# A change to a kernel

A Trainium2 kernel in raw Bass. Each change is traced through the code before it is run; then its result is given, and at the end why.

## The inputs

The reference program's inputs, by name, type and shape:

~~~text
x: float32 [6250, 128]
src: int32 [106250]
dst: int32 [106250]
edge_type_4: int32 [106250]
edge_weight: float32 [106250]
L0_gnn_W: float32 [128, 128]
L0_gnn_b: float32 [128]
L1_gnn_W1: float32 [4, 256, 128]
L1_gnn_b1: float32 [4, 128]
L1_gnn_W2: float32 [4, 128, 128]
L1_gnn_b2: float32 [4, 128]
L1_gnn_W_ih: float32 [384, 128]
L1_gnn_W_hh: float32 [384, 128]
L1_gnn_b_ih: float32 [384]
L1_gnn_b_hh: float32 [384]
~~~

## The kernel

This version passes the check below. Parts that the changes do not touch are left out, as marked.

~~~python
from contextlib import ExitStack
import numpy as np
import concourse.bass as bass
from concourse import mybir
from concourse.alu_op_type import AluOpType as ALU
F32 = mybir.dt.float32
BF16 = mybir.dt.bfloat16
I32 = mybir.dt.int32
ACT = mybir.ActivationFunctionType
AX = mybir.AxisListType.X
P = 128
WIN = 32
GT = 4
PR = 2
GP = GT // PR
NG = 4
UT = GT * NG
CW = 125
LAG = 4
FAR = 1.0e6
EPS = 1e-5
def gnn_program(nc, x, src, dst, etype, eweight, W0, b0, W1, b1, W2, b2, Wih, Whh, bih, bhh, out,
                force_general=False):
    N, D = x.shape
    E = src.shape[0]
    T = W1.shape[0]
    KEYS = WIN * T
    NCH = N // CW
    NTILE = -(-E // P)
    NB = -(-NTILE // UT)
    NT = NB * UT
    NBLK = 4
    PB = NT // PR // NBLK
    NCOL = NT + UT
    NW = -(-N // WIN)
# ... lines 36 to 41 stand in the diff
    p_tab = nc.dram_tensor("p_tab", [N, T * D], F32).ap()
    q_tab = nc.dram_tensor("q_tab", [NPAD, T * D], F32).ap()
    h_tab = nc.dram_tensor("h_tab", [NCH * P, CW], F32).ap()
    c_tab = nc.dram_tensor("c_tab", [NCH * T, CW], F32).ap()
    base_tab = nc.dram_tensor("base_tab", [NT // PR], I32).ap()
    p_rows = p_tab.rearrange("n (t d) -> (n t) d", t=T)
    q_rows = q_tab.rearrange("n (t d) -> (n t) d", t=T)
    with ExitStack() as ctx:
        def sb(name, shape, dt=F32):
            return ctx.enter_context(nc.sbuf_tensor(name, shape, dt))
        def sem(name):
            return ctx.enter_context(nc.semaphore(name))
        xs = sb("xs", [P, NCH, D])
        accs = sb("accs", [P, NPAD * T])
        acc0 = accs[:, 0:NPAD]
        cnt = accs[0:T, NPAD:2 * NPAD]
        A0 = 2 * NPAD
        def tmp(n, dt=F32):
# ... lines 60 to 68 stand in the diff
        w_t = sb("w_t", [P, NCOL])
        src_t = sb("src_t", [P, NCOL], I32)
        src4_t = sb("src4_t", [P, NCOL], I32)
        base_row = sb("base_row", [1, NT // PR], I32)
        base_f = sb("base_f", [PB, NBLK])
# ... lines 74 to 80 stand in the diff
        ones = sb("ones", [P, P])
        iota = sb("iota", [P, KEYS])
        w0t = sb("w0t", [P, D])
        w1a = sb("w1a", [P, T, D])
        w1b = sb("w1b", [P, T, D])
        w2 = sb("w2", [P, T, D])
        b2s = sb("b2s", [T, D])
        wih = sb("wih", [P, 3, D])
        whh = sb("whh", [P, 3, D])
        brow = sb("brow", [1, (1 + T) * D])
        b0r = sb("b0r", [P, D])
        b1r = sb("b1r", [P, T * D])
        bg_raw = sb("bg_raw", [6, D])
        bg = sb("bg", [P, 6])
        brz = sb("brz", [P, 2])
        G = sb("G", [P, NG, GT, D])
        rowno = sb("rowno", [P, 2, UT], I32)
        hot = sb("hot", [P, NG, GT, KEYS])
        hotT = sb("hotT", [P, 2, GT * P])
        rows = sb("rows", [P, 2, GT, D])
        qwin = sb("qwin", [P, NG, GP, D])
# ... lines 102 to 117 stand in the diff
        stf = st[:, :, :].rearrange("p a b -> p (a b)")
        gru = stf[:, 0:5 * CW].rearrange("p (a b) -> p a b", a=5)
# ... lines 120 to 129 stand in the diff
        class Steps:
            def __init__(self, key, names, ahead=1):
                self.sem, self.names, self.m, self.ahead = s[key], names.split(), len(names.split()), ahead
            def start(self, eng):
                eng.sem_inc(self.sem, self.ahead * self.m)
            def at(self, name, c, back=0):
                return c * self.m + ((self.ahead - back) * self.m + self.names.index(name) + 1)
            def wait(self, eng, name, c, back=0):
# ... lines 138 to 152 stand in the diff
        n_pair_last = E // (PR * P) - (NBLK - 1) * PB
        n_tail = E % (PR * P)
        assert 0 < n_tail and n_pair_last == PB - 1
        def bcast(ap, n):
# ... lines 157 to 180 stand in the diff
            eng.wait_ge(s["baseout"], 16)
            eng.dma_start(base_row[:, :], base_tab.rearrange("(a n) -> a n", a=1)).then_inc(s["basein"], 16)
            eng.wait_ge(s["qpad"], 1)
            half = (NPAD - N) // 2
            eng.dma_start(q_tab[N:N + half, :], zrows[0:half, :]).then_inc(s["mid_st"], 16)
            eng.dma_start(q_tab[N + half:NPAD, :], zrows[0:NPAD - N - half, :]).then_inc(s["upd_st"], 16)
        def act_prologue(eng):
            eng.wait_ge(s["const"], 5)
            def ld(to, ap):
                eng.dma_start(to, ap).then_inc(s["wload"], 16)
            ld(w_raw[:, 0, :], W0)
            ld(w_raw[:, 1:4, :], Wih.rearrange("(k p) d -> p k d", k=3))
            ld(w_raw[:, 4:7, :], Whh.rearrange("(k p) d -> p k d", k=3))
            ld(brow[:, 0:D], b0.rearrange("(a d) -> a d", a=1))
            ld(brow[:, D:], b1.rearrange("(a t) d -> a (t d)", a=1))
            ld(bg_raw[0:3, :], bih.rearrange("(k d) -> k d", k=3))
            ld(bg_raw[3:6, :], bhh.rearrange("(k d) -> k d", k=3))
            ld(w1a[:, :, :], W1[:, 0:D, :].rearrange("t f g -> f t g"))
# ... lines 199 to 204 stand in the diff
            eng.activation(whh[:, :, :].rearrange("p k d -> p (k d)"), pb[1][:, 0:3 * D], ACT.Copy)
            eng.activation(bg[:, :], pb[1][:, 384:390], ACT.Copy)
            eng.activation(b1r[:, :], pb[3][:, :], ACT.Copy)
            eng.activation(b0r[:, :], pb[2][:, 0:D], ACT.Copy).then_inc(s["sets"], 1)
        def act_edges(eng):
            for n, to in enumerate((src_t, rel_t, typ_t, w_t, src4_t, key_t)):
                eng.wait_ge(s["preT"], n + 1)
                b = 4 + 2 * (n % 2)
                half = NT // 2
                for k in range(2):
                    ins = eng.activation(
                        to[:, k * half:(k + 1) * half].rearrange("e (g p r) -> e g r p", g=NBLK // 2, r=PR),
                        pb[b + k][:, 0:half].rearrange("e (g r p) -> e g r p", g=NBLK // 2, r=PR), ACT.Copy)
                ins.then_inc(s["preC"], 1)
            eng.wait_ge(s["preC"], 6)
            eng.activation(src_t[:, NT:], src_t[:, 0:UT], ACT.Copy)
# ... lines 221 to 227 stand in the diff
                eng.transpose(pb[1][:, k * D:(k + 1) * D], w_raw[:, 4 + k, :], ident[:, :])
            eng.transpose(pb[1][:, 384:390], bg_raw[:, :], ident[0:6, 0:6])
# ... lines 230 to 239 stand in the diff
                b = 4 + 2 * (n % 2)
                for k in range(NBLK * PR):
                    c = k * PB % (NT // 2)
                    ins = eng.transpose(pb[b + 2 * k // (NBLK * PR)][:, c:c + PB],
                                        a[:, k // PR, k % PR * P:(k % PR + 1) * P], ident[0:PB, 0:PB])
                ins.then_inc(s["preT"], 1)
        def pool_prologue(eng):
            L = NBLK - 1
            eng.memset(dst_i[:, L, :], int(FAR)).then_inc(s["pads"], 1)
            eng.memset(src_i[:, L, :], 0).then_inc(s["pads"], 1)
            eng.memset(typ_i[:, L, :], 0).then_inc(s["pads"], 1)
            eng.memset(w_a[:, L, :], 0.0).then_inc(s["pads"], 1)
            eng.memset(ones[:, :], 1.0).then_inc(s["const"], 1)
            eng.wait_ge(s["const"], 1)
            eng.affine_select(out=ident[:, :], in_=ones[:, :], compare_op=ALU.is_equal, fill=0.0, base=0,
                              pattern=[[-1, P]], channel_multiplier=1).then_inc(s["const"], 1)
            eng.iota(iota[:, :], [[1, KEYS]], base=0, channel_multiplier=0,
                     allow_small_or_imprecise_dtypes=True).then_inc(s["const"], 1)
            eng.iota(tile_no[:, :], [[PR * PB, NBLK]], base=0, channel_multiplier=PR,
                     allow_small_or_imprecise_dtypes=True).then_inc(s["const"], 1)
# ... lines 260 to 418 stand in the diff
                    step(j, n, q, w, NG - q if last else NG)
                    if c is not None:
                        chunk(c, j * (UT // PR), q)
            def alone(c, pairs):
                for k in range(NG):
                    chunk(c, pairs, k)
            if general:
                with eng.Fori(0, NW) as w:
                    if sweep_start:
                        sweep_start(w * NB, w)
                    with eng.Fori(0, NB - 1) as j:
                        body(j, w * NB + j, w)
                    body(NB - 1, w * NB + (NB - 1), w, last=True)
                    if sweep_end:
                        sweep_end(w)
                with eng.Fori(0, NCH) as c:
# ... lines 435 to 445 left out
        class Group:
            def __init__(self, j, n, q, ahead=0):
# ... lines 448 to 452 left out
                turn = 1 if q + ahead < NG else 2
# ... lines 454 to 457 left out
        def pairs_in(eng, key, g, back=0, p=0):
            eng.wait_ge(s[key], g.pair + (RING * GP - back * GP + p))
        def bases(eng, j, w, first=0, many=UT // PR):
            if w is not None:
                return [w * WIN] * many
            _, v = nc.values_load_multi_w_load_instructions(
                base_row[0:1, bass.ds(j * (UT // PR) + first, many)], engines=[eng.engine], min_val=0, max_val=LASTB,
                skip_runtime_bounds_check_because="they were clamped to this range")
            return v
        def first_rownos(eng, layer_no, table, ev):
            eng.tensor_copy(rowno[:, layer_no, :], table[:, 0:UT]).then_inc(s[ev], NG)
        def next_rownos(eng, layer_no, table, ev, g):
            eng.tensor_copy(rowno[:, layer_no, g.slot * GT:(g.slot + 1) * GT],
                            table[:, bass.ds(g.col + UT, GT)]).then_inc(s[ev], 1)
        def sums_in(eng, key, pairs):
            eng.wait_ge(s[key], pairs + RING * GP)
        def l0_pool(eng, general):
            def sweep_end(w):
                eng.wait_ge(s["out0"], (w + 1) * (NB * NG) + RING)
                apart(eng)
                for k in s_g0:
                    eng.dma_reset(range(k.num, k.num + 1))
# ... lines 480 to 486 stand in the diff
                apart(eng)
                for t in range(GT):
                    k = g.slot * GT + t
                    eng.indirect_dma_start(G[:, g.slot, t, :], None, t0_tab,
                                           bass.IndirectOffsetOnAxis(rowno[:, 0, k:k + 1], 0)).then_inc(s_g0[g.slot], 16)
            layer(eng, general, step, lambda c, pairs, k: None, sweep_end=sweep_end)
        def l0_dve(eng, general):
            eng.sem_inc(s["hot0"], RING)
            eng.sem_inc(s["acc0"], RING * GP)
# ... lines 496 to 504 stand in the diff
                eng.tensor_tensor(typehot[:, g.slot], mid(iota[:, 0:T], GT), bcast(typ_t[:, cols], T), ALU.is_equal)
                eng.tensor_tensor(nodehot[:, g.slot], mid(iota[:, 0:WIN], GT), bcast(rel_t[:, cols], WIN),
                                  ALU.is_equal).then_inc(s["dv0"], 1)
                eng.wait_ge(s["dv0"], g.gi + 1)
                eng.tensor_tensor(nodew[:, g.slot], nodehot[:, g.slot], bcast(w_t[:, cols], WIN),
                                  ALU.mult).then_inc(s["hot0"], 1)
            AHEAD = 2
            base = {}
            def step(j, n, q, w, left):
# ... lines 514 to 518 left out
                eng.wait_ge(*grp("out0", g))
                next_rownos(eng, 0, src_t, "idx0", g)
                o = pb[g.two]
                for p in range(GP):
# ... lines 523 to 525 left out
                    eng.tensor_tensor(a, o[:, p * WIN:(p + 1) * WIN], a, ALU.add)
                    a = cnt[:, bass.ds(b, WIN)]
                    eng.tensor_tensor(a, o[0:T, 256 + p * WIN:256 + (p + 1) * WIN], a, ALU.add).then_inc(s["acc0"], 1)
# ... lines 529 to 531 left out
            def sweep_end(w):
                eng.wait_ge(s["hot0"], (w + 1) * (NB * NG) + RING)
                eng.tensor_scalar(rel_t[:, :], rel_t[:, :], float(-WIN), None, ALU.add).then_inc(s["shift"], 1)
                eng.wait_ge(s["shift"], w + 1)
            def chunk(c, pairs, k):
                xc = xs[0:CW, bass.ds(c, 1), :].rearrange("p a d -> p (a d)")
                if k == 0:
                    MP.wait(eng, "sumsT", c)
                    MA.wait(eng, "x1", c, 1)
                    MD.done(eng.tensor_tensor(x1s, pb[6][0:CW, 0:D], xc, ALU.add))
# ... lines 542 to 548 stand in the diff
            layer(eng, general, step, chunk, sweep_start, sweep_end)
            MA.wait(eng, "cnt", NCH - 1)
            MD.wait(eng, "q", NCH - 1)
            eng.memset(accs[:, 0:A0], 0.0).then_inc(s["zeroed"], 1)
        def l0_act(eng, general):
            MA.start(eng)
            def chunk(c, pairs, k):
                cols = bass.ds(c * CW, CW)
                if k == 0:
                    sums_in(eng, "acc0", pairs)
                    eng.wait_ge(s["mid_st"], c * 64 + 16)
                    MP.wait(eng, "sumsT", c, 1)
                    MA.done(eng.activation(st[:, 0, 0:CW], acc0[:, cols], ACT.Copy))
                    MA.done(eng.activation(g_cnt[:, :], cnt[:, cols], ACT.Copy))
# ... lines 563 to 569 stand in the diff
                if k == 2:
                    MP.wait(eng, "pq", c)
                    MA.done(eng.activation(st[0:CW, 1, :], pb[7][0:CW, :], ACT.Copy))
            layer(eng, general, lambda *a: None, chunk)
        def l0_pe(eng, general):
            eng.sem_inc(s["out0"], RING)
            MP.start(eng)
            eng.wait_ge(s["t0_done"], 2 * NH + 2)
            def step(j, n, q, w, left):
                g = Group(j, n, q)
                eng.wait_ge(*grp("hot0", g))
                eng.wait_ge(s_g0[g.slot], g.gathered)
                pairs_in(eng, "acc0", g, back=1)
                o = pb[g.two]
                for t in range(GT):
                    p = t // PR
                    eng.matmul(o[:, p * WIN:(p + 1) * WIN], G[:, g.slot, t, :], nodew[:, g.slot, t, :],
                               start=t % PR == 0, stop=t % PR == PR - 1)
                for t in range(GT):
                    p = t // PR
                    ins = eng.matmul(o[0:T, 256 + p * WIN:256 + (p + 1) * WIN], typehot[:, g.slot, t, :],
                                     nodehot[:, g.slot, t, :], start=t % PR == 0, stop=t % PR == PR - 1)
                ins.then_inc(s["out0"], 1)
            def sweep_end(w):
                eng.wait_ge(s["swept0"], w + 1)
            def chunk(c, pairs, k):
                if k == 0:
                    MA.wait(eng, "sums", c)
                    MD.wait(eng, "x1", c, 1)
                    MP.done(eng.transpose(pb[6][0:CW, 0:D], st[:, 0, 0:CW], ident[:, :]))
                if k == 1:
                    MD.wait(eng, "h", c)
                    MA.wait(eng, "hT", c, 1)
                    MP.done(eng.transpose(pb[6][:, 256:256 + CW], st[0:CW, 0, P:2 * P], ident[0:CW, 0:CW]))
                if k == 2:
                    MA.wait(eng, "hT", c)
                    MA.wait(eng, "p", c, 1)
                    MD.wait(eng, "q", c, 1)
# ... lines 608 to 611 left out
        def l0_sp(eng, general):
            def store(to, ap):
                eng.dma_start(to, ap).then_inc(s["mid_st"], 16)
            def chunk(c, pairs, k):
                if k == 0:
                    MA.wait(eng, "cnt", c)
                    store(c_tab[bass.ds(c * T, T), :], g_cnt[:, :])
                if k == 1:
                    MA.wait(eng, "hT", c)
                    store(h_tab[bass.ds(c * P, P), :], h1s[:, :])
                if k == 2:
                    MA.wait(eng, "p", c)
                    store(p_tab[bass.ds(c * CW, CW), :], st[0:CW, 1, :])
                    MD.wait(eng, "q", c)
# ... lines 626 to 628 left out
        def l1_pool(eng, general):
            def sweep_end(w):
                eng.wait_ge(s["out1"], (w + 1) * (NB * NG) + RING)
# ... lines 632 to 635 left out
                eng.sem_inc(s["swept1"], 1)
            eng.wait_ge(s["mid_st"], MID_STORED)
            R = (NW if general else 1) * NB * NG
            eng.wait_ge(s["out0"], R + RING)
            def step(j, n, q, w, left):
                g = Group(j, n, q)
                eng.wait_ge(s["idx1"], g.gi + 1)
                eng.wait_ge(*grp("sum1", g, NG))
                apart(eng)
                for t in range(GT):
                    k = g.slot * GT + t
                    eng.indirect_dma_start(G[:, g.slot, t, :], None, p_rows,
                                           bass.IndirectOffsetOnAxis(rowno[:, 1, k:k + 1], 0)).then_inc(s_g1[g.slot], 16)
            layer(eng, general, step, lambda c, pairs, k: None, sweep_end=sweep_end)
        def l1_sp(eng, general):
            eng.wait_ge(s["mid_st"], MID_STORED)
            eng.wait_ge(s["upd_st"], 16)
            def chunk(c, pairs, k):
                if k == 0:
                    UD.wait(eng, "diff", c, 1)
                    eng.dma_start(h1s[:, :], h_tab[bass.ds(c * P, P), :]).then_inc(s["upd_ld"], 16)
                    eng.dma_start(g_cnt[:, :], c_tab[bass.ds(c * T, T), :]).then_inc(s["upd_ld"], 16)
                if k == NG - 1:
                    UD.wait(eng, "out", c)
                    eng.dma_start(out[bass.ds(c * CW, CW), :], o_st[0:CW, :]).then_inc(s["upd_st"], 16)
# ... lines 661 to 664 left out
            def windows(g, first):
                eng.wait_ge(*grp("exp1", g, NG))
                for p in range(GP):
                    b = base["v"][(g.slot - first) * GP + p]
                    eng.dma_start(qwin[:, g.slot, p, :], q_rows[bass.ds(b * T, KEYS), :]).then_inc(s_q[g.slot], 16)
            def step(j, n, q, w, left):
# ... lines 671 to 681 left out
            eng.wait_ge(s["upd_st"], 16 * NCH + 16)
        def l1_dve(eng, general):
            eng.sem_inc(s["hot1"], RING)
            eng.sem_inc(s["sum1"], RING)
            eng.sem_inc(s["acc1"], RING * GP)
            UD.start(eng)
            first_rownos(eng, 1, src4_t, "idx1")
            eng.wait_ge(s["zeroed"], 2)
            def hots(g):
                eng.wait_ge(*grp("out1", g, NG))
                eng.tensor_tensor(hot[:, g.slot], mid(iota[:, :], GT), bcast(key_t[:, bass.ds(g.col, GT)], KEYS),
                                  ALU.is_equal).then_inc(s["hot1"], 1)
            def total(g):
                eng.wait_ge(*grp("exp1", g))
                eng.wait_ge(s_g1[g.slot], g.gathered)
                eng.wait_ge(*grp("out1", g, 2))
                eng.tensor_tensor(rows[:, g.two], pb[2 + g.two][:, :].rearrange("p (t d) -> p t d", d=D), G[:, g.slot],
                                  ALU.add).then_inc(s["sum1"], 1)
                next_rownos(eng, 1, src4_t, "idx1", g)
            base = {}
            def step(j, n, q, w, left):
# ... lines 703 to 709 left out
                eng.wait_ge(*grp("out1", g))
                for p in range(GP):
                    pairs_in(eng, "acc1", g, p=p)
                    a = accs[:, bass.ds(base["v"][q * GP + p] * T, KEYS)]
                    eng.tensor_tensor(a, pb[4 + g.two][:, p * KEYS:(p + 1) * KEYS], a, ALU.add).then_inc(s["acc1"], 1)
# ... lines 715 to 718 left out
            def sweep_end(w):
                eng.wait_ge(s["hot1"], (w + 1) * (NB * NG) + RING)
                eng.tensor_scalar(key_t[:, :], key_t[:, :], float(-KEYS), None, ALU.add).then_inc(s["shift"], 1)
                eng.wait_ge(s["shift"], w + (1 + NW))
                eng.wait_ge(s["swept1"], w + 1)
# ... lines 724 to 742 left out
        def l1_act(eng, general):
            eng.sem_inc(s["tc1"], RING)
            eng.sem_inc(s["relu1"], RING)
            UA.start(eng)
            eng.activation(tiny[:, 1:2], tiny[:, 0:1], ACT.Sigmoid)
            def hot_copy(g):
                eng.wait_ge(*grp("tr1", g))
                eng.wait_ge(*grp("exp1", g, 2))
                eng.activation(hotT[:, g.two, :], pb[g.two][:, :], ACT.Copy).then_inc(s["tc1"], 1)
            def relu(g):
                eng.wait_ge(*grp("sum1", g))
                eng.activation(rows[:, g.two], rows[:, g.two], ACT.Relu).then_inc(s["relu1"], 1)
            def step(j, n, q, w, left):
# ... lines 756 to 778 left out
        def l1_pe(eng, general):
            for k in ("tr1", "exp1", "out1"):
                eng.sem_inc(s[k], RING)
# ... lines 782 to 784 left out
            MD.wait(eng, "q", NCH - 1)
            MA.wait(eng, "p", NCH - 1)
            def turn(g):
                eng.wait_ge(*grp("hot1", g))
                eng.wait_ge(*grp("tc1", g, 2))
                for t in range(GT):
                    ins = eng.transpose(pb[g.two][:, t * P:(t + 1) * P], hot[:, g.slot, t, :], ident[:, :])
                ins.then_inc(s["tr1"], 1)
            def expand(g):
                eng.wait_ge(*grp("tc1", g))
                eng.wait_ge(s_q[g.slot], g.loaded)
                eng.wait_ge(*grp("sum1", g, 2))
                for t in range(GT):
                    ins = eng.matmul(pb[2 + g.two][:, t * D:(t + 1) * D], hotT[:, g.two, t * P:(t + 1) * P],
                                     qwin[:, g.slot, t // PR, :], start=True, stop=True)
                ins.then_inc(s["exp1"], 1)
            def sums(g):
                eng.wait_ge(*grp("relu1", g))
                pairs_in(eng, "acc1", g, back=1)
                for t in range(GT):
                    p = t // PR
                    ins = eng.matmul(pb[4 + g.two][:, p * KEYS:(p + 1) * KEYS], rows[:, g.two, t, :], hot[:, g.slot, t, :],
                                     start=t % PR == 0, stop=t % PR == PR - 1)
                ins.then_inc(s["out1"], 1)
            def step(j, n, q, w, left):
# ... lines 810 to 843 left out
        def choose(eng, programs):
            eng.wait_ge(s["prep"], 1)
            flag = nc.values_load(flag_i[0:1, 0:1], engines=[eng.engine], min_val=0, max_val=1)
# ... lines 847 to 859 left out
        def _(eng):
            act_prologue(eng)
            act_edges(eng)
            first_act(eng)
            choose(eng, [l0_act, l1_act])
        @block.tensor
        def _(eng):
            pe_prologue(eng)
            pe_edges(eng)
            first_pe(eng)
# ... lines 870 to 876 stand in the diff
        @block.gpsimd
        def _(eng):
            pool_prologue(eng)
            pool_edges(eng)
            choose(eng, [l0_pool, l1_pool])
_INS = ["x", "src", "dst", "edge_type_4", "edge_weight", "L0_gnn_W", "L0_gnn_b", "L1_gnn_W1", "L1_gnn_b1", "L1_gnn_W2",
        "L1_gnn_b2", "L1_gnn_W_ih", "L1_gnn_W_hh", "L1_gnn_b_ih", "L1_gnn_b_hh"]
# ... lines 884 to 896 left out
~~~

## The check

Each version is built for the chip and then run in the instruction-level simulator with its race detector on. The run must end, and the outputs must be finite and agree with the reference within bounds. A version can fail by a data race, a semaphore race, a deadlock, NaN or inf, wrong values, a read of memory that it has not written, or a refusal by the build. The simulator fills memory that was never written with NaN and refuses most reads of bytes that still belong to an earlier tile.

## Change 1, to the kernel above

~~~diff
--- before.py
+++ after.py
@@ -36,6 +36,7 @@
     NPAD = NW * WIN
     LASTB = NPAD - WIN
     PCH = 5
+    NH = NCH // (2 * PCH)
     assert NBLK * PB * PR == NT and PB <= P
     assert D == P and KEYS == P and NCH * CW == N and CW <= P and NCH % (2 * PCH) == 0
     t0_tab = nc.dram_tensor("t0_tab", [N, D], F32).ap()
@@ -60,9 +61,9 @@
             t = accs[0:PB, A0 + n * ECOL:A0 + (n + 1) * ECOL]
             return (t if dt == F32 else t.bitcast(dt)).rearrange("p (g e) -> p g e", g=NBLK)
         ECOL = NBLK * PR * P
-        assert A0 + 11 * ECOL <= NPAD * T
+        assert A0 + 10 * ECOL <= NPAD * T
         dst_i, src_i, typ_i = tmp(0, I32), tmp(1, I32), tmp(2, I32)
-        w_a, dst_a, src_a, typ_a, rel_a, key_a, src4_a, bad_a = (tmp(n) for n in range(3, 11))
+        w_a, src_a, typ_a, rel_a, key_a, src4_a, cap_a = (tmp(n) for n in range(3, 10))
         rel_t = sb("rel_t", [P, NCOL])
         key_t = sb("key_t", [P, NCOL])
         typ_t = sb("typ_t", [P, NCOL])
@@ -74,7 +75,10 @@
         base_i = sb("base_i", [PB, NBLK], I32)
         tile_no = sb("tile_no", [PB, NBLK])
         late = sb("late", [PB, NBLK])
-        badp = sb("badp", [P, 4])
+        top = sb("top", [PB, NBLK])
+        low = sb("low", [PB, NBLK])
+        bad = sb("bad", [PB, 3, NBLK])
+        badp = sb("badp", [P, 2])
         tiny = sb("tiny", [P, 2])
         flag_i = sb("flag_i", [1, 1], I32)
         ident = sb("ident", [P, P])
@@ -102,16 +106,19 @@
         nodehot = sb("nodehot", [P, NG, GT, WIN], BF16)
         nodew = sb("nodew", [P, NG, GT, WIN])
         typehot = sb("typehot", [P, NG, GT, T], BF16)
-        stats = sb("stats", [P, 2 * PCH, 6])
-        mv = sb("mv", [P, 2 * PCH, 2])
-        sd = sb("sd", [P, 2 * PCH])
-        rs = sb("rs", [P, 2 * PCH])
+        stats = sb("stats", [P, 1, 6])
+        mv = sb("mv", [P, 2])
+        sd = sb("sd", [P, 1])
+        rs = sb("rs", [P, 1])
         st = sb("st", [P, 3, T * D])
         h1s = sb("h1s", [P, CW])
         x1s = st[0:CW, 0, 2 * P:3 * P]
         h0t = st[:, :, :].rearrange("p a b -> p (a b)")[:, 0:2 * PCH * P].rearrange("p (a b) -> p a b", a=2)
         w_raw = qwin[:, :, :, :].rearrange("p a b d -> p (a b) d")[:, 0:7, :]
         zrows = rows[:, 0, :, :].rearrange("p t d -> p (t d)")
+        xstats = rows[0:CW, 1, :, :].rearrange("p t d -> p (t d)")[:, 0:NCH * 6].rearrange("p (c k) -> p c k", k=6)
+        shift0, var0, sd0, rs0 = (rows[0:CW, 1, :, :].rearrange("p t d -> p (t d)")[:, (6 + i) * NCH:(7 + i) * NCH]
+                                  for i in range(4))
         h0 = hot[:, :, :, :].rearrange("p a b k -> p (a b k)")
         t0s = G[:, :, :, :].rearrange("p a b k -> p (a b k)")
         g_cnt = sb("g_cnt", [T, CW])
@@ -120,10 +127,10 @@
         o_st = stf[:, 2 * T * D:2 * T * D + D]
         pb = [ctx.enter_context(nc.psum_tensor(f"bank{i}", [P, 512], F32)) for i in range(8)]
         s = {n: sem("s_" + n) for n in (
-            "x0 x1 edges pads const wload wT rows_in sets prep scan flagsum flag preT preC baseout basein fload qpad "
-            "ln_d ln_a ln_p t0_store0 t0_store1 last_t0 zeroed "
-            "t0_done t0_free xcopy dv dv0 wrap idx0 idx1 swept0 swept1 zero hot0 out0 acc0 hot1 tr1 tc1 exp1 sum1 relu1 out1 acc1 shift "
+            "dst_in edges pads const wload wT step sets prep scan flagsum stats0 preT preC baseout basein qpad "
+            "sqrt0 norm0 tr0 copy0 mm0 t0_done t0_store0 t0_store1 zeroed dv0 wrap idx0 idx1 swept0 swept1 zero hot0 out0 acc0 hot1 tr1 tc1 exp1 sum1 relu1 out1 acc1 shift "
             "mid_d mid_a mid_p mid_st upd_d upd_a upd_p upd_ld upd_st").split()}
+        s_x = [sem(f"s_x{i}") for i in range(NH)]
         s_g0 = [sem(f"s_gather0_{q}") for q in range(NG)]
         s_g1 = [sem(f"s_gather1_{q}") for q in range(NG)]
         s_q = [sem(f"s_qwin{q}") for q in range(NG)]
@@ -138,15 +145,12 @@
                 eng.wait_ge(self.sem, self.at(name, c, back))
             def done(self, ins):
                 ins.then_inc(self.sem, 1)
-        MD = Steps("mid_d", "x1 stats mean eps inv newton half rstd two h q")
+        MD = Steps("mid_d", "x1 stats mean eps inv twice half rstd h q")
         MA = Steps("mid_a", "sums cnt x1 sqrt hT p")
         MP = Steps("mid_p", "sumsT hT pq")
         UD = Steps("upd_d", "rh pre diff zdiff new out")
         UA = Steps("upd_a", "agg r z n")
         UP = Steps("upd_p", "agg gates outT")
-        LD = Steps("ln_d", "stats mean eps inv newton half rstd two h")
-        LA = Steps("ln_a", "sqrt hT")
-        LP = Steps("ln_p", "hT t0", 2)
         RING = 4
         def apart(eng):
             eng.nop(nofuse=True)
@@ -157,24 +161,29 @@
             return ap.unsqueeze(2).to_broadcast([ap.shape[0], ap.shape[1], n])
         def mid(ap, n):
             return ap.unsqueeze(1).to_broadcast([ap.shape[0], n, ap.shape[1]])
-        def load_edges(eng, ap, to):
+        def load_edges(eng, ap, to, pads, ev):
             W = PR * P
             cut = (NBLK - 1) * PB * W
-            eng.dma_start(to[:, 0:NBLK - 1, :], ap[0:cut].rearrange("(g p e) -> p g e", p=PB, e=W)).then_inc(s["edges"], 16)
-            eng.wait_ge(s["pads"], 4)
+            eng.dma_start(to[:, 0:NBLK - 1, :], ap[0:cut].rearrange("(g p e) -> p g e", p=PB, e=W)).then_inc(s[ev], 16)
+            eng.wait_ge(s["pads"], pads)
             eng.dma_start(to[0:n_pair_last, NBLK - 1, :],
-                          ap[cut:cut + n_pair_last * W].rearrange("(p e) -> p e", e=W)).then_inc(s["edges"], 16)
+                          ap[cut:cut + n_pair_last * W].rearrange("(p e) -> p e", e=W)).then_inc(s[ev], 16)
             eng.dma_start(to[n_pair_last:PB, NBLK - 1, 0:n_tail],
-                          ap[E - n_tail:E].rearrange("(a e) -> a e", a=1)).then_inc(s["edges"], 16)
-        EDGES_IN = 4 * 3 * 16
+                          ap[E - n_tail:E].rearrange("(a e) -> a e", a=1)).then_inc(s[ev], 16)
+        DST_IN = 3 * 16
+        EDGES_IN = 3 * 3 * 16
         WLOADS = 12 * 16
         def sp_prologue(eng):
-            for ap, to in ((dst, dst_i), (src, src_i), (etype, typ_i), (eweight, w_a)):
-                load_edges(eng, ap, to)
-            half = NCH // 2
-            for i, k in enumerate(("x0", "x1")):
-                eng.dma_start(xs[0:CW, i * half:(i + 1) * half, :],
-                              x[i * half * CW:(i + 1) * half * CW, :].rearrange("(c p) d -> p c d", p=CW)).then_inc(s[k], 16)
+            def load_x(i):
+                m = 2 * PCH
+                eng.dma_start(xs[0:CW, i * m:(i + 1) * m, :],
+                              x[i * m * CW:(i + 1) * m * CW, :].rearrange("(c p) d -> p c d", p=CW)).then_inc(s_x[i], 16)
+            load_edges(eng, dst, dst_i, 1, "dst_in")
+            load_x(0)
+            for n, (ap, to) in enumerate(((src, src_i), (etype, typ_i), (eweight, w_a))):
+                load_edges(eng, ap, to, n + 2, "edges")
+            for i in range(1, NH):
+                load_x(i)
             eng.wait_ge(s["prep"], 4)
             with nc.allow_non_contiguous_dma(reason="one small transposition of the bases"):
                 eng.dma_start(base_tab.rearrange("(g p) -> p g", p=PB), base_i[:, :]).then_inc(s["baseout"], 16)
@@ -199,6 +208,7 @@
             ld(w1b[:, :, :], W1[:, D:2 * D, :].rearrange("t f g -> f t g"))
             ld(w2[:, :, :], W2.rearrange("t f g -> f t g"))
             ld(b2s[:, :], b2)
+            eng.activation(tiny[:, 1:2], tiny[:, 0:1], ACT.Sqrt)
             eng.wait_ge(s["wT"], 1)
             eng.activation(w0t[:, :], pb[0][:, 0:D], ACT.Copy)
             eng.activation(wih[:, :, :].rearrange("p k d -> p (k d)"), pb[0][:, D:4 * D], ACT.Copy)
@@ -221,7 +231,9 @@
             eng.activation(src4_t[:, NT:], src4_t[:, 0:UT], ACT.Copy).then_inc(s["wrap"], 1)
         def pe_prologue(eng):
             eng.wait_ge(s["const"], 3)
-            eng.wait_ge(s["wload"], 11 * 16)
+            eng.wait_ge(s["scan"], 1)
+            eng.matmul(pb[2][:, 256:257], ones[0:PB, :], badp[0:PB, 0:1], start=True, stop=True).then_inc(s["flagsum"], 1)
+            eng.wait_ge(s["wload"], WLOADS)
             for k in range(4):
                 eng.transpose(pb[0][:, k * D:(k + 1) * D], w_raw[:, k, :], ident[:, :])
             for k in range(3):
@@ -230,10 +242,7 @@
             eng.matmul(pb[2][:, 0:D], ones[0:1, :], brow[:, 0:D], start=True, stop=True)
             eng.matmul(pb[3][:, :], ones[0:1, :], brow[:, D:], start=True, stop=True).then_inc(s["wT"], 1)
         def pe_edges(eng):
-            eng.wait_ge(s["scan"], 1)
-            eng.wait_ge(s["sets"], 1)
-            eng.matmul(pb[3][:, 0:1], ones[0:PB, :], badp[0:PB, 3:4], start=True, stop=True).then_inc(s["flagsum"], 1)
-            eng.wait_ge(s["prep"], 5)
+            eng.wait_ge(s["prep"], 6)
             for n, a in enumerate((src_a, rel_a, typ_a, w_a, src4_a, key_a)):
                 if n >= 2:
                     eng.wait_ge(s["preC"], n - 1)
@@ -260,159 +269,165 @@
             eng.memset(tiny[:, 0:1], 1.0).then_inc(s["const"], 1)
             eng.memset(zrows, 0.0).then_inc(s["qpad"], 1)
         def pool_edges(eng):
-            eng.wait_ge(s["edges"], EDGES_IN)
-            eng.tensor_copy(typ_a, typ_i).then_inc(s["dv"], 1)
-            eng.tensor_copy(src_a, src_i).then_inc(s["dv"], 1)
-            eng.tensor_copy(dst_a, dst_i).then_inc(s["dv"], 1)
-            eng.wait_ge(s["dv"], 2)
-            eng.tensor_scalar(src4_a, src_a, float(T), None, ALU.mult).then_inc(s["dv"], 1)
-            eng.wait_ge(s["dv"], 4)
-            eng.tensor_tensor(src4_a, src4_a, typ_a, ALU.add).then_inc(s["dv"], 1)
-            eng.memset(h0, 0.0).then_inc(s["zero"], 1)
             eng.memset(accs[:, 0:A0], 0.0).then_inc(s["zero"], 1)
-        def dve_edges(eng):
+            eng.wait_ge(s["preT"], 6)
+            eng.memset(accs[:, A0:], 0.0).then_inc(s["zeroed"], 1)
+        in_order = [0]
+        def seq(eng, ins):
+            in_order[0] += 1
+            ins.then_inc(s["step"], 1)
+            eng.wait_ge(s["step"], in_order[0])
+        def dve_scan(eng):
             eng.wait_ge(s["const"], 4)
-            eng.wait_ge(s["dv"], 5)
-            p = [0]
-            def seq(ins):
-                p[0] += 1
-                ins.then_inc(s["rows_in"], 1)
-                eng.wait_ge(s["rows_in"], p[0])
-            seq(eng.tensor_scalar(base_f[:, :], dst_a[:, :, 0], float(LASTB), None, ALU.min))
-            seq(eng.tensor_tensor(rel_a, dst_a, bcast(base_f[:, :], PR * P), ALU.subtract))
-            seq(eng.tensor_scalar(bad_a, rel_a, float(WIN) - 0.5, None, ALU.is_gt))
-            seq(eng.scalar_tensor_tensor(bad_a, rel_a, FAR / 2, bad_a, ALU.is_lt, ALU.mult))
-            seq(eng.tensor_reduce(badp[0:PB, 0:1], bad_a, mybir.AxisListType.XY, ALU.max))
-            seq(eng.tensor_scalar(bad_a, rel_a, -0.5, None, ALU.is_lt))
-            seq(eng.tensor_reduce(badp[0:PB, 1:2], bad_a, mybir.AxisListType.XY, ALU.max))
-            seq(eng.tensor_scalar(late[:, :], tile_no[:, :], CW / UT, -float(CW * (LAG - 1)) + 0.25, ALU.mult, ALU.add))
-            seq(eng.tensor_scalar(late[:, :], late[:, :], float(LASTB), None, ALU.min))
-            seq(eng.tensor_tensor(late[:, :], base_f[:, :], late[:, :], ALU.is_lt))
-            seq(eng.tensor_reduce(badp[0:PB, 2:3], late[:, :], AX, ALU.max))
-            seq(eng.tensor_reduce(badp[0:PB, 3:4], badp[0:PB, 0:3], AX, ALU.max))
+            eng.wait_ge(s["dst_in"], DST_IN)
+            eng.tensor_scalar(cap_a, dst_i, float(N - 1), None, ALU.min)
+            eng.tensor_reduce(low[:, :], dst_i, AX, ALU.min)
+            eng.tensor_scalar(late[:, :], tile_no[:, :], CW / UT, -float(CW * (LAG - 1)) + 0.25, ALU.mult, ALU.add)
+            seq(eng, eng.tensor_scalar(base_f[:, :], dst_i[:, :, 0], float(LASTB), None, ALU.min))
+            eng.tensor_reduce(top[:, :], cap_a, AX, ALU.max)
+            seq(eng, eng.tensor_scalar(late[:, :], late[:, :], float(LASTB), None, ALU.min))
+            eng.tensor_tensor(bad[:, 0, :], base_f[:, :], late[:, :], ALU.is_lt)
+            eng.tensor_tensor(bad[:, 1, :], low[:, :], base_f[:, :], ALU.is_lt)
+            seq(eng, eng.tensor_tensor(top[:, :], top[:, :], base_f[:, :], ALU.subtract))
+            seq(eng, eng.tensor_scalar(bad[:, 2, :], top[:, :], float(WIN) - 0.5, None, ALU.is_gt))
             if force_general:
-                seq(eng.tensor_scalar(badp[0:PB, 3:4], badp[0:PB, 3:4], 1.0, None, ALU.add))
-            eng.sem_inc(s["scan"], 1)
+                seq(eng, eng.tensor_scalar(bad[:, 2, :], bad[:, 2, :], 1.0, None, ALU.add))
+            eng.tensor_reduce(badp[0:PB, 0:1], bad[:, :, :], mybir.AxisListType.XY, ALU.max).then_inc(s["scan"], 1)
+        def dve_flag(eng):
             eng.wait_ge(s["flagsum"], 1)
-            seq(eng.tensor_scalar(badp[:, 0:1], pb[3][:, 0:1], 0.5, None, ALU.is_gt))
+            seq(eng, eng.tensor_scalar(badp[:, 0:1], pb[2][:, 256:257], 0.5, None, ALU.is_gt))
             eng.tensor_copy(flag_i[:, :], badp[0:1, 0:1]).then_inc(s["prep"], 1)
             eng.tensor_scalar(badp[:, 1:2], badp[:, 0:1], -1.0, 1.0, ALU.mult, ALU.add).then_inc(s["prep"], 1)
             eng.wait_ge(s["prep"], 2)
             eng.tensor_scalar(base_f[:, :], base_f[:, :], badp[0:PB, 1:2], None, ALU.mult).then_inc(s["prep"], 1)
             eng.wait_ge(s["prep"], 3)
             eng.tensor_copy(base_i[:, :], base_f[:, :]).then_inc(s["prep"], 1)
-            seq(eng.tensor_tensor(rel_a, dst_a, bcast(base_f[:, :], PR * P), ALU.subtract))
+        def dve_edges(eng):
+            eng.wait_ge(s["edges"], EDGES_IN)
+            eng.tensor_copy(src_a, src_i)
+            eng.tensor_copy(typ_a, typ_i)
+            seq(eng, eng.tensor_tensor(rel_a, dst_i, bcast(base_f[:, :], PR * P), ALU.subtract))
+            eng.scalar_tensor_tensor(src4_a, src_a, float(T), typ_a, ALU.mult, ALU.add).then_inc(s["prep"], 1)
             eng.scalar_tensor_tensor(key_a, rel_a, float(T), typ_a, ALU.mult, ALU.add).then_inc(s["prep"], 1)
             eng.wait_ge(s["sets"], 1)
-            eng.tensor_tensor(brz[:, :], bg[:, 0:2], bg[:, 3:5], ALU.add).then_inc(s["sets"], 1)
-        def ln_dve(eng, S, A, c, m, o, get, put):
-            for i in range(m):
-                if i == 0:
-                    apart(eng)
-                ins = eng.bn_stats(stats[0:CW, o + i, :], get(i))
-            S.done(ins)
+            eng.tensor_tensor(brz[:, :], bg[:, 0:2], bg[:, 3:5], ALU.add)
+        def ln_dve(eng, S, A, c, src_rows, to):
+            var, sq, r = mv[0:CW, 1:2], sd[0:CW, :], rs[0:CW, :]
+            apart(eng)
+            S.done(eng.bn_stats(stats[0:CW, 0, :], src_rows))
             S.wait(eng, "stats", c)
             apart(eng)
-            for i in range(m):
-                ins = eng.bn_aggr(mv[0:CW, o + i, :], stats[0:CW, o + i, :])
-            S.done(ins)
+            S.done(eng.bn_aggr(mv[0:CW, :], stats[0:CW, 0, :]))
             S.wait(eng, "mean", c)
-            var, sq, r = mv[0:CW, o:o + m, 1], sd[0:CW, o:o + m], rs[0:CW, o:o + m]
             S.done(eng.tensor_scalar(var, var, EPS, None, ALU.add))
             A.wait(eng, "sqrt", c)
             S.done(eng.reciprocal(r, sq))
             S.wait(eng, "inv", c)
-            S.done(eng.tensor_tensor(r, r, var, ALU.mult))
-            S.wait(eng, "newton", c)
-            S.done(eng.tensor_tensor(sq, r, sq, ALU.add))
+            S.done(eng.scalar_tensor_tensor(sq, r, var, sq, ALU.mult, ALU.add))
+            S.wait(eng, "twice", c)
+            S.done(eng.reciprocal(r, sq))
             S.wait(eng, "half", c)
-            S.done(eng.reciprocal(r, sq))
+            S.done(eng.tensor_scalar(r, r, 2.0, None, ALU.mult))
             S.wait(eng, "rstd", c)
-            S.done(eng.tensor_scalar(r, r, 2.0, None, ALU.mult))
-            S.wait(eng, "two", c)
-            for i in range(m):
-                ins = eng.tensor_scalar(put(i), get(i), mv[0:CW, o + i, 0:1], rs[0:CW, o + i:o + i + 1],
-                                        ALU.subtract, ALU.mult)
-            S.done(ins)
-        def ln_act(eng, S, D_, c, m, o):
+            S.done(eng.tensor_scalar(to, src_rows, mv[0:CW, 0:1], r, ALU.subtract, ALU.mult))
+        def ln_act(eng, S, D_, c):
             D_.wait(eng, "eps", c)
-            S.done(eng.activation(sd[0:CW, o:o + m], mv[0:CW, o:o + m, 1], ACT.Sqrt))
-        NH = NCH // (2 * PCH)
+            S.done(eng.activation(sd[0:CW, :], mv[0:CW, 1:2], ACT.Sqrt))
         HALF = PCH * P
-        def halves(eng, f):
+        def nodes(ap, m=PCH):
+            return ap.rearrange("p (i n) -> p i n", n=P)[:, 0:m, 0:CW]
+        def dve_stats(eng):
+            for c in range(NCH):
+                if c % (2 * PCH) == 0:
+                    eng.wait_ge(s_x[c // (2 * PCH)], 16)
+                ins = eng.bn_stats(xstats[:, c, :], xs[0:CW, c, :])
+            seq(eng, ins)
+            mean_e, m2_e, mean_o, m2_o = (xstats[:, :, i] for i in (1, 2, 4, 5))
+            eng.tensor_tensor(shift0, mean_e, mean_o, ALU.add)
+            eng.tensor_tensor(var0, m2_e, m2_o, ALU.add)
+            seq(eng, eng.tensor_tensor(rs0, mean_e, mean_o, ALU.subtract))
+            seq(eng, eng.scalar_tensor_tensor(rs0, rs0, 0.25, rs0, ALU.mult, ALU.mult))
+            seq(eng, eng.scalar_tensor_tensor(var0, var0, 1.0 / D, rs0, ALU.mult, ALU.add))
+            eng.tensor_scalar(var0, var0, EPS, None, ALU.add).then_inc(s["stats0"], 1)
+            eng.wait_ge(s["sqrt0"], 1)
+            seq(eng, eng.reciprocal(rs0, sd0))
+            seq(eng, eng.tensor_tensor(rs0, rs0, var0, ALU.mult))
+            seq(eng, eng.tensor_tensor(sd0, rs0, sd0, ALU.add))
+            seq(eng, eng.reciprocal(rs0, sd0))
+            eng.scalar_tensor_tensor(shift0, shift0, -1.0, rs0, ALU.mult, ALU.mult).then_inc(s["stats0"], 1)
+            eng.tensor_scalar(sd0, rs0, 2.0, None, ALU.mult).then_inc(s["stats0"], 1)
+        def lagged(eng, first, second):
+            first(0, 0)
+            with eng.Fori(0, NH - 1) as j:
+                first(j, 1)
+                second(j, 0)
+                first(j + 1, 0)
+                second(j, 1)
+            first(NH - 1, 1)
+            second(NH - 1, 0)
+            second(NH - 1, 1)
+        def first_act(eng):
+            eng.wait_ge(s["stats0"], 1)
+            eng.activation(sd0, var0, ACT.Sqrt).then_inc(s["sqrt0"], 1)
+            eng.wait_ge(s["stats0"], 3)
             with eng.Fori(0, NH) as j:
-                f(j)
-        def first_dve(eng):
-            LD.start(eng)
-            eng.sem_inc(s["t0_done"], 2)
-            def body(j):
                 for a in range(2):
                     c = j * 2 + a
-                    hc = lambda i: h0[0:CW, a * HALF + i * P:a * HALF + (i + 1) * P]
-                    eng.wait_ge(s["xcopy"], c + 1)
-                    ln_dve(eng, LD, LA, c, PCH, a * PCH, hc, hc)
-                for a in range(2):
-                    c = j * 2 + a
-                    LP.wait(eng, "t0", c)
-                    eng.wait_ge(s["t0_free"], c + 1)
-                    q = t0s[:, a * HALF:(a + 1) * HALF].rearrange("p (i d) -> p i d", d=D)
-                    eng.tensor_tensor(q[:, 0:4, :], pb[4 + 2 * a][:, :].rearrange("p (i d) -> p i d", d=D),
-                                      mid(b0r[:, :], 4), ALU.add)
-                    eng.tensor_tensor(q[:, 4, :], pb[5 + 2 * a][:, 0:D], b0r[:, :], ALU.add).then_inc(s["t0_done"], 1)
-            halves(eng, body)
-        def first_act(eng):
-            LA.start(eng)
-            eng.activation(tiny[:, 1:2], tiny[:, 0:1], ACT.Sqrt)
-            eng.wait_ge(s["x0"], 16)
-            eng.wait_ge(s["x1"], 16)
-            eng.wait_ge(s["zero"], 1)
-            def body(j):
-                for a in range(2):
-                    c = j * 2 + a
-                    LP.wait(eng, "hT", c, 2)
-                    eng.activation(h0[0:CW, a * HALF:(a + 1) * HALF],
-                                   xs[0:CW, bass.ds(c * PCH, PCH), :].rearrange("p c d -> p (c d)"),
-                                   ACT.Copy).then_inc(s["xcopy"], 1)
-                for a in range(2):
-                    c = j * 2 + a
-                    ln_act(eng, LA, LD, c, PCH, a * PCH)
-                    LP.wait(eng, "hT", c)
-                    LP.wait(eng, "t0", c, 2)
-                    eng.activation(h0t[:, a, 0:512], pb[2 * a][:, :], ACT.Relu)
-                    LA.done(eng.activation(h0t[:, a, 512:HALF], pb[2 * a + 1][:, 0:HALF - 512], ACT.Relu))
-            halves(eng, body)
+                    eng.wait_ge(s["tr0"], c + 1)
+                    for i in range(PCH):
+                        k = bass.ds(c * PCH + i, 1)
+                        ins = eng.activation(h0[0:CW, a * HALF + i * P:a * HALF + (i + 1) * P],
+                                             xs[0:CW, k, :].rearrange("p c d -> p (c d)"), ACT.Relu,
+                                             bias=shift0[:, k], scale=sd0[:, k])
+                    ins.then_inc(s["norm0"], 1)
         def first_pe(eng):
-            LP.start(eng)
+            eng.sem_inc(s["tr0"], 2)
+            eng.sem_inc(s["mm0"], 2)
             eng.wait_ge(s["sets"], 1)
             eng.wait_ge(s["preC"], 6)
-            def body(j):
-                for a in range(2):
-                    c = j * 2 + a
-                    LD.wait(eng, "h", c)
-                    LA.wait(eng, "hT", c, 1)
-                    for i in range(PCH):
-                        ins = eng.transpose(pb[2 * a + i // 4][:, (i % 4) * P:(i % 4 + 1) * P],
-                                            h0[:, a * HALF + i * P:a * HALF + (i + 1) * P], ident[:, :])
-                    LP.done(ins)
-                    LA.wait(eng, "hT", c)
-                    eng.wait_ge(s["t0_done"], c + 1)
-                    for i in range(PCH):
-                        ins = eng.matmul(pb[4 + 2 * a + i // 4][:, (i % 4) * P:(i % 4 + 1) * P],
-                                         h0t[:, a, i * P:(i + 1) * P], w0t[:, :], start=True, stop=True)
-                    LP.done(ins)
-            halves(eng, body)
+            def turn(j, a):
+                c = j * 2 + a
+                eng.wait_ge(s["norm0"], c + 1)
+                eng.wait_ge(s["copy0"], c + 1)
+                for i in range(PCH):
+                    ins = eng.transpose(pb[2 * a + i // 4][:, (i % 4) * P:(i % 4) * P + CW],
+                                        h0[0:CW, a * HALF + i * P:a * HALF + (i + 1) * P], ident[0:CW, 0:CW])
+                ins.then_inc(s["tr0"], 1)
+            def product(j, a):
+                c = j * 2 + a
+                eng.wait_ge(s["copy0"], c + 3)
+                eng.wait_ge(s["t0_done"], c + 1)
+                for i in range(PCH):
+                    ins = eng.matmul(pb[4 + 2 * a + i // 4][0:CW, (i % 4) * P:(i % 4 + 1) * P],
+                                     h0t[:, a, i * P:i * P + CW], w0t[:, :], start=True, stop=True)
+                ins.then_inc(s["mm0"], 1)
+            lagged(eng, turn, product)
+        def first_dve(eng):
+            eng.sem_inc(s["copy0"], 2)
+            eng.sem_inc(s["t0_done"], 2)
+            def copy(j, a):
+                c = j * 2 + a
+                eng.wait_ge(s["tr0"], c + 3)
+                eng.wait_ge(s["mm0"], c + 1)
+                eng.tensor_copy(nodes(h0t[:, a, 0:512], 4), nodes(pb[2 * a][:, :], 4))
+                eng.tensor_copy(h0t[:, a, 512:512 + CW], pb[2 * a + 1][:, 0:CW]).then_inc(s["copy0"], 1)
+            def add_b0(j, a):
+                eng.wait_ge(s["mm0"], j * 2 + (a + 3))
+                eng.wait_ge(s["t0_store%d" % a], j * 16 + 16)
+                q = t0s[0:CW, a * HALF:(a + 1) * HALF].rearrange("p (i d) -> p i d", d=D)
+                eng.tensor_tensor(q[:, 0:4, :], pb[4 + 2 * a][0:CW, :].rearrange("p (i d) -> p i d", d=D),
+                                  mid(b0r[0:CW, :], 4), ALU.add)
+                eng.tensor_tensor(q[:, 4, :], pb[5 + 2 * a][0:CW, 0:D], b0r[0:CW, :], ALU.add).then_inc(s["t0_done"], 1)
+            lagged(eng, copy, add_b0)
         def first_sp(eng):
-            eng.sem_inc(s["t0_free"], 2)
-            def body(j):
+            for a in range(2):
+                eng.sem_inc(s["t0_store%d" % a], 16)
+            with eng.Fori(0, NH) as j:
                 for a in range(2):
                     eng.wait_ge(s["t0_done"], j * 2 + (a + 3))
                     eng.dma_start(t0_tab[bass.ds((j * 2 + a) * (PCH * CW), PCH * CW), :].rearrange("(i p) d -> p i d", p=CW),
                                   t0s[0:CW, a * HALF:(a + 1) * HALF].rearrange("p (i d) -> p i d", d=D)
                                   ).then_inc(s["t0_store%d" % a], 16)
-                for a in range(2):
-                    eng.wait_ge(s["t0_store%d" % a], j * 16 + 16)
-                    eng.sem_inc(s["t0_free"], 1)
-            halves(eng, body)
         def layer(eng, general, step, chunk, sweep_start=None, sweep_end=None):
             def body(j, n, w, last=False, c=None):
                 for q in range(NG):
@@ -480,7 +495,7 @@
                     eng.sem_clear(k)
                 eng.sem_inc(s["swept0"], 1)
             for a in range(2):
-                eng.wait_ge(s["t0_store%d" % a], NH * 16)
+                eng.wait_ge(s["t0_store%d" % a], NH * 16 + 16)
             def step(j, n, q, w, left):
                 g = Group(j, n, q)
                 eng.wait_ge(s["idx0"], g.gi + 1)
@@ -496,9 +511,7 @@
             MD.start(eng)
             eng.wait_ge(s["wrap"], 1)
             first_rownos(eng, 0, src_t, "idx0")
-            eng.wait_ge(s["zero"], 2)
-            eng.wait_ge(s["preT"], 6)
-            eng.memset(accs[:, A0:], 0.0).then_inc(s["zeroed"], 1)
+            eng.wait_ge(s["zero"], 1)
             def hots(g):
                 cols = bass.ds(g.col, GT)
                 eng.wait_ge(*grp("out0", g, NG))
@@ -542,7 +555,7 @@
                     MD.wait(eng, "x1", c)
                 if k == 1:
                     MP.wait(eng, "hT", c, 1)
-                    ln_dve(eng, MD, MA, c, 1, 0, lambda i: x1s, lambda i: st[0:CW, 0, P:2 * P])
+                    ln_dve(eng, MD, MA, c, x1s, st[0:CW, 0, P:2 * P])
                 if k == 2:
                     MP.wait(eng, "pq", c)
                     MD.done(eng.tensor_tensor(st[0:CW, 2, :], pb[5][0:CW, :], b1r[0:CW, :], ALU.add))
@@ -563,7 +576,7 @@
                 if k == 1:
                     MD.wait(eng, "x1", c)
                     MA.done(eng.activation(xs[0:CW, bass.ds(c, 1), :].rearrange("p a d -> p (a d)"), x1s, ACT.Copy))
-                    ln_act(eng, MA, MD, c, 1, 0)
+                    ln_act(eng, MA, MD, c)
                     MP.wait(eng, "hT", c)
                     MP.wait(eng, "pq", c, 1)
                     MA.done(eng.activation(h1s[:, :], pb[6][:, 256:256 + CW], ACT.Relu))
@@ -870,7 +883,10 @@
             choose(eng, [l0_pe, l1_pe])
         @block.vector
         def _(eng):
+            dve_scan(eng)
+            dve_flag(eng)
             dve_edges(eng)
+            dve_stats(eng)
             first_dve(eng)
             eng.wait_ge(s["basein"], 16)
             choose(eng, [l0_dve, l1_dve])
~~~

### Trace

1. The hunks in order.
 - `NH` moves up. The temporaries in `accs` drop from 11 to 10, and `top`, `low`, `bad` and a two-column `badp` appear.
 - `stats`, `mv`, `sd` and `rs` shrink. `xstats`, `shift0`, `var0`, `sd0` and `rs0` live in `rows[0:CW, 1]`.
 - The semaphore list changes, `s_x` is new, and `MD` loses one name.
 - Edge and x loads get separate semaphores and pad counts.
 - The flag sum moves to `pb[2][:, 256:257]` in `pe_prologue`, and `pe_edges` waits for `prep` 6.
 - Pool loses its copies and the `h0` memset, and takes over `accs[:, A0:]`.
 - The DVE scan, flag, edges and statistics are rewritten. The first stage is lagged over `tr0`, `copy0`, `mm0`, `t0_done` and `t0_store`.
 - `l0_pool`, `l0_dve`, `l0_act` and the vector block follow.

2. Do the rows in `rows` fit? T = KEYS/WIN = 4 and ECOL = 1024. The old assertion needs 2*NPAD >= 11264, so NPAD >= 5632, and NCH is a multiple of 10. N = 6250 gives NCH = 50, NPAD = 6272 and NH = 5. N = 7500 would need 120320 B of `accs` and 30720 B of `xs`, which with the printed buffers and six edge tables looks too large. At NCH = 50 the last slice ends at 10*50 = 500 of 512. `zrows` is slot 0, so it is disjoint.

3. Loads and pads. Pool memsets `dst_i`, `src_i`, `typ_i`, `w_a` in that order. The loads wait for pads 1, 2, 3, 4 in the same order. `dst_in` ends at 48 and `edges` at 9*16 = 144, and both waits ask for the total. Each `s_x[i]` carries one DMA. Tmp names: 3 + 7 = 10.

4. `dve_scan`, operand by operand. `cap_a`, `low` and `late` precede the first `seq`, whose wait covers them. `top` and the second `late` precede the second. `bad[:,0]`, `bad[:,1]` and the subtraction precede the third, and `bad[:,2]` precedes the fourth. The reduction then reads three written planes. Padding of 1.0e6 is capped to N-1, so the last tile can at worst raise the flag, which selects the general path.

5. `dve_flag` and `dve_edges`. `prep` goes 1, 2, 3, 4, then `src4_a` 5 and `key_a` 6. `src_a` and `typ_a` are covered by the `seq` on `rel_a`. PE waits for 6, after DVE has waited for `edges`, so `w_a` is in. `brz` has no increment now. The printed waits on `sets` ask only for 1, and later DVE increments cover the layer 1 reader.

6. Could the prologues wait in a ring? `scan` needs only const 4 and `dst_in`. PE then sums and sends `flagsum`, waits for 192 on `wload` (12 loads), and sends `wT`. ACT sends `sets`. DVE reaches `sets` after `flagsum`. `preT` needs `prep` 6, and ACT then reaches `first_act`. No edge leads backwards.

7. The flag's bank. PE writes `pb[2][:, 256:257]`, then later `eng.matmul(pb[2][:, 0:D], ones[0:1, :], ...)`. DVE reads column 256 after `flagsum`. Does anything order that read before the second matmul? `wload` comes from ACT DMAs and says nothing of DVE, so no semaphore does. The bytes are disjoint: columns 0..127 against 256. `start=True` clears written bits, not data, so the sum survives. The Trainium skill's PSUM page says a collision is by bank and quadrant at the same time. Between the two PE writes stand seven 128-wide transposes, the `bg_raw` transpose and the `wload` wait, while DVE's read of one column follows the increment at once. An overlap in time is unlikely, yet it remains unordered by bank.

8. Statistics. `bn_stats` fills six numbers per chunk, and indices 1, 2, 4, 5 are taken as mean and M2 for even and odd elements. The variance is (M2e+M2o)/128 + 0.25*(me-mo)^2, correct if M2 is a sum of squares. Then rs = 1/sd, times var, plus sd gives 2*sqrt, whose reciprocal is half of rstd. `shift0` = -(2*mean)*rstd/2 and `sd0` = rstd. ACT waits for `stats0` 3, covering both. Relu(x*rstd - mean*rstd) is the normalised value after relu, so the later plain copy out of PSUM is right. `xs` reaches ACT through DVE's `s_x` waits.

9. The lagged pipeline. PE runs turn0, turn1, product0, turn2, product1. DVE runs copy0, copy1, add0, copy2, add1.
 - Turn c needs `copy0` >= c+1: c=0 and c=1 pass on the initial 2, and c=2 needs copy0 done.
 - Copy c=2 needs `tr0` 5 and `mm0` 3, product0 having been issued before turn2.
 - Product2 needs `copy0` 5 and `t0_done` 3, and add0 precedes copy2.
 - At the end, c = 9: turn9, product8, product9 against copy9, add8, add9, with `mm0` reaching 12.
 - ACT needs `tr0` >= c+1, so turn c-2 has freed its half of `h0`.
 No cycle appears.

10. Stores. `t0_store` starts at 16. Add at j waits for j*16+16, so at j=1 the first store has landed, and one DMA per semaphore is in flight. Pool's final wait is 5*16+16 = 96, the total. PE's `2 * NH + 2` = 12 is also the total.

11. Shapes and initialisation. Transposes take 125 partitions and write 125 columns. Copies and product read only those columns, and product and add use 0:CW partitions. Removing the zero fill of `h0` therefore leaves no unwritten read. Banks 0, 1 and 3 are free after `sets`, bank 2 after `sets` and `prep` 6, 4 to 7 after `preC` 6.

12. Zeroing. Pool clears `accs[:, A0:]` after `preT` 6, by which point DVE's reads precede `prep` 6 and PE has finished. `zero` 1 covers 0:A0. `zeroed` reaches 2 from Pool and DVE, and layer 1 waits for the total.

13. `ln_dve` issues ten `MD` steps with x1 and q, matching the ten names. "twice" reads r after "inv" and `var` after "eps".

14. Weighing. The riskiest new access is the DVE read of bank 2. It is closed for bytes by the disjoint columns, but for the bank only by the time between the matmuls. The dynamic `[CW,1]` bias and scale are a smaller build risk. Everything else is ordered, so a pass is forecast, with a race on bank 2 as the chief alternative.

Verdict before the run: it passes the check (chance of passing: 66 in 100).

### Result

The version deadlocked.

~~~text
DeadlockException: Deadlock detected!
simulate(): machine quiescent with 65 timeline(s) still parked — deadlock:
  core 0 I-1602: parked on SemWait { wait: SyncWait { sync_type: semaphore, id: 104, ant_name: Some("s_wload"), wait_mode: sem_ge_imm, wait_value: Some(192), wait_reg: None }, receive_overhead_ns: 29 }
  core 0 I-3062: parked on SemWa
~~~

## Trying a fix

The message, cut after its second entry, shows instruction I-1602 parked until `s_wload` reaches 192. That is `eng.wait_ge(s["wload"], WLOADS)` in `pe_prologue`, where the change replaced `11 * 16`. `act_prologue` calls `ld` eleven times: three for `w_raw`, two for `brow`, two for `bg_raw`, then `w1a`, `w1b`, `w2` and `b2s`. Each adds 16, so the count stops at 176; step 6 took twelve. PE never sends `wT`, ACT waits for it before `sets`, and DVE waits for `sets` in `dve_edges`. No printed line adds a twelfth load. A repair must ask for 176. Restoring the literal does so; lowering `WLOADS` itself could weaken a left-out wait that uses the name. No other printed line waits on `wload`.

~~~diff
--- before.py
+++ after.py
@@ -234,5 +234,5 @@
             eng.wait_ge(s["scan"], 1)
             eng.matmul(pb[2][:, 256:257], ones[0:PB, :], badp[0:PB, 0:1], start=True, stop=True).then_inc(s["flagsum"], 1)
-            eng.wait_ge(s["wload"], WLOADS)
+            eng.wait_ge(s["wload"], 11 * 16)
             for k in range(4):
                 eng.transpose(pb[0][:, k * D:(k + 1) * D], w_raw[:, k, :], ident[:, :])
~~~

Eleven loads reach 176, so PE passes, sends `wT`, and `sets` and `preT` follow. All eleven must still land, so no weight is read early. The patch adds no instruction or space. The deadlock hid everything after the prologue: the unordered DVE read of `pb[2]` column 256 beside the later matmul into that bank, the lagged first stage, and any left-out wait for a second `sets` increment. Their counts on printed lines close, so a pass is likelier than not. Chance of passing: 77 in 100.

The patched version failed with a data race.

~~~text
PsumBankConflict: PSUM bank conflict (core 0): PE WRITE(bank2) and the earlier DVE READ(bank2) both use PSUM bank 2, partitions 0-31, and nothing orders them: the earlier instruction is DVE instruction #12 and engine PE is only synchronized with DVE instructions through #11. Two engines may not access one 2048-byte PSUM bank within the same 32-partition quadrant at the same time, reads included and whether or not their bytes overlap (here partitions 0-127 on DVE and 0-127 on PE): the bank is one single-ported RAM per partition and the hardware does not arbitrate. On trn2 the NEFF runs to completion and NRT reports TRAINIUM_NC_ERROR_TYPE_PSUM_COLLISION (NRT_EXEC_COMPLETED_WITH_ERR, code 1004), a colliding read can return corrupted data and a colliding Activation or DVE write is mostly dropped; measured for every pairing of a PE write, an Activation read or write and a DVE read or write in one block, clean across quadrants and across banks. Order the two with a semaphore wait, or put them on different banks. (neuron-cc's scheduler fences such pairs, in a pass concourse does not run; Ti
~~~

### A second try, on top of the first

The first fault is gone: PE now passes the `wload` wait, and a second fault that the deadlock hid shows. The message, cut at its end, names a PE write to bank 2 that nothing orders after DVE instruction #12, a read of that bank; PE is synchronized only through #11. The read is `dve_flag` taking `pb[2][:, 256:257]`; the write is the `brow` matmul into `pb[2][:, 0:D]`. The change moved the flag sum from `pb[3]` after `sets` into this bank, and `flagsum` orders only the first PE write before the read. Disjoint columns do not help, as step 7 half saw. PE must wait for the read. `prep` 1 supplies that: DVE waits for the read's `step` before `flag_i`, and needs nothing later from PE. Every bank already has a user, so waiting beats moving the sum.

~~~diff
--- before.py
+++ after.py
@@ -240,4 +240,5 @@
                 eng.transpose(pb[1][:, k * D:(k + 1) * D], w_raw[:, 4 + k, :], ident[:, :])
             eng.transpose(pb[1][:, 384:390], bg_raw[:, :], ident[0:6, 0:6])
+            eng.wait_ge(s["prep"], 1)
             eng.matmul(pb[2][:, 0:D], ones[0:1, :], brow[:, 0:D], start=True, stop=True)
             eng.matmul(pb[3][:, :], ones[0:1, :], brow[:, D:], start=True, stop=True).then_inc(s["wT"], 1)
~~~

`prep` 1 comes after DVE has seen its bank 2 read complete, so the matmul is ordered behind that read. No ring forms: up to there DVE needs only the constants, `dst_in` and `flagsum`, which PE sends earlier. Later `prep` increments follow on the same engine, so the lower wait stays sound. Printed reads of the other banks have their waits. What remains is a fault further on, such as a left-out wait for `sets` 2. Chance of passing: 83 in 100.

The patched version passed the check.

The run confirms that the wait for 176 and the order on bank 2 suffice for the check; the patched version was not run on a chip. The patch cures both faults. The `brow` matmuls and `wT` now wait for DVE's `flag_i` copy, which follows the flag read. "Every bank already has a user, so waiting beats moving the sum" is false as a reason: `pe_edges` first writes `pb[4]` after `prep` 6, behind that read, so the sum could stand there.

## Why change 1 failed

A wait can pass only if the increments that the code makes reach its value; a constant's name adds none. Before the change a literal equal to the loads issued protected PE. The rule is the code's arithmetic, and the Trainium skill's page on debugging hangs names unsatisfiable semaphore waits as a cause, so a chip would hang too (not run).

The second fault has its own rule: two engines on one PSUM bank and quadrant need an order, whichever bytes they use. Before, the sum stood in `pb[3]`, and `pe_edges` waited for `prep` 5, which follows DVE's read, before PE went on.

The trace in hindsight. Step 6 went wrong. It wrote that PE "waits for 192 on `wload` (12 loads)" and took the number of loads from the constant; the `ld(...)` lines were not counted. Eight stand in the printed kernel and three more in the diff's context. Step 1 also left out that the hunk replaces `eng.wait_ge(s["wload"], 11 * 16)` with `WLOADS`. That disagreement was visible in the diff: that hunk shows the replaced literal, and an earlier hunk shows `WLOADS = 12 * 16` as context. "No edge leads backwards" was true but could not exclude a wait for an increment that never comes.

Step 7 raised the second fault and was right that no semaphore orders the two accesses. Step 14 then leaned on elapsed time, which orders nothing, and still forecast a pass. The first try's run refused that pair once the deadlock was gone; the patched version orders it by `prep` 1.

To carry over. When a change alters a wait value, count the increments that the issuing lines really make and compare the total with the new value, even if it is a named constant that already stood in the passing code. Where two engines use the same PSUM bank and 32-partition quadrant, look for an order by semaphores between the two accesses, direct or through other instructions; neither disjoint columns nor elapsed time stands in for one.
